# Four-layer float32 transformer with attention and mixture-of-experts feed-forward

A Trainium2 kernel in raw Bass, and a series of changes to it. Each change is traced through the code, then its result is given.

Five engines run their own instruction streams over eight groups of 512 rows, ordered by semaphores, most of whose awaited counts come from `Signal.at`. `run` makes seven looped trips and one last trip, in which layer 0's experts work on one group while the attention phases of the next group are interleaved; the last trip starts layer 1 on group 0. Eight blocks of four steps follow, block 0's first step being already done in the last trip: `pool` scatters rows into per-expert DRAM lists, `sp` loads 128-row tiles of them, `pe`, `act` and `dve` compute each tile, and `pool` gathers the results back. The three lists are first filled from a tile `zeros`, cleared by `pool` and copied out by DMAs that `act` issues. `dve` and `pool` await `zeroed` at the start of the last trip, before layer 1 writes anything into `lists[0]`.

## The inputs

The reference program's inputs, by name, type and shape:

~~~text
x: float32 [32, 128, 128]
ctx_768: float32 [32, 128, 96]
L0_xattn_Wv: float32 [64, 128]
L0_xattn_bv: float32 [64]
L0_xattn_Wt: float32 [64, 96]
L0_xattn_bt: float32 [64]
L0_ffn_router_w: float32 [8, 128]
L0_ffn_actor_w1: float32 [50, 128]
L0_ffn_actor_b1: float32 [50]
L0_ffn_actor_w2: float32 [6, 50]
L0_ffn_actor_b2: float32 [6]
L0_ffn_gate_w: float32 [8, 336, 128]
L0_ffn_up_w: float32 [8, 336, 128]
L0_ffn_down_w: float32 [8, 128, 336]
L1_xattn_Wq: float32 [128, 128]
L1_xattn_bq: float32 [128]
L1_xattn_Wk: float32 [96, 128]
L1_xattn_bk: float32 [128]
L1_xattn_Wv: float32 [96, 128]
L1_xattn_bv: float32 [128]
L1_ffn_Wr: float32 [128, 8]
L1_ffn_W1: float32 [8, 128, 512]
L1_ffn_W2: float32 [8, 512, 128]
L2_xattn_Wq: float32 [128, 128]
L2_xattn_bq: float32 [128]
L2_xattn_Wk: float32 [96, 128]
L2_xattn_bk: float32 [128]
L2_xattn_Wv: float32 [96, 128]
L2_xattn_bv: float32 [128]
L2_xattn_Wo: float32 [128, 128]
L2_xattn_bo: float32 [128]
L2_ffn_gate_W: float32 [8, 128]
L2_ffn_w1_e: float32 [8, 128, 512]
L2_ffn_w3_e: float32 [8, 128, 512]
L2_ffn_w2_e: float32 [8, 512, 128]
L2_ffn_w1_s: float32 [8, 128, 64]
L2_ffn_w3_s: float32 [8, 128, 64]
L2_ffn_w2_s: float32 [8, 64, 128]
L3_xattn_Wq: float32 [128, 128]
L3_xattn_bq: float32 [128]
L3_xattn_Wk: float32 [128, 96]
L3_xattn_bk: float32 [128]
L3_xattn_Wv: float32 [128, 96]
L3_xattn_bv: float32 [128]
L3_xattn_Wo: float32 [128, 128]
L3_xattn_bo: float32 [128]
L3_ffn_Wr: float32 [128, 8]
L3_ffn_br: float32 [8]
L3_ffn_W1: float32 [8, 128, 256]
L3_ffn_b1: float32 [8, 256]
L3_ffn_W2: float32 [8, 256, 128]
L3_ffn_b2: float32 [8, 128]
~~~

## The kernel

This version passes the check below. Parts that the changes do not touch are left out, as marked.

~~~python
from contextlib import ExitStack
import concourse.bass as bass
from concourse import mybir
ALU = mybir.AluOpType
ACT = mybir.ActivationFunctionType
AX = mybir.AxisListType
F32 = mybir.dt.float32
U32 = mybir.dt.uint32
P = 128
GROUPS = 8
T = 4
N = T * P
C = 96
EXPERTS = 8
LAYERS = 4
HEADS, HD = 16, 8
QUADS = T * 4
HID0 = 64
ACTOR, MAX_K = 50, 6
LN_EPS, COS_EPS = 1e-5, 1e-8
GELU_A, GELU_C = 0.7978845608028654, 0.044715
ROWS = [112, 128, 128, 128]
PER_UNIT = [3, 4, 4, 2]
UNITS = [8, 8, 9, 8]
GATED = [True, False, True, False]
CHUNKS = [a * b for a, b in zip(PER_UNIT, UNITS)]
LAG = 2
HRING = 4
BANKS = 4
NORM2 = [7, 7, 24, 24, None]
PRE_LEN = [NORM2[0] + 8, NORM2[1] + 9, NORM2[2] + 9, NORM2[3] + 9, 1]
GATE_SCALE = [0.5, 1.0, 0.25, 1.0]
SHARED_GATE = 0.5 * 0.5 / 8
STEPS = GROUPS // 2
BLOCKS = [(1, 0, None), (1, 4, 1), (2, 0, 1), (2, 4, 2), (3, 0, 2), (3, 4, 3), (4, 0, 3), (4, 4, None)]
MAX_TILES = 40
QUOTA = MAX_TILES // STEPS
SHARED = T
TILES = [(QUOTA if L is not None else 0) + (SHARED if K == 2 else 0) for K, _, L in BLOCKS]
LIST = STEPS * N
ROWS_D = EXPERTS * LIST + MAX_TILES * P
RING = 4
HIDDEN = {1: 512, 2: 512, 3: 256}
TURNS = {2: [0, 1, 2, 5, 6, 7, 8, 9, 10, 11, 12, 27, 28, 29, 30, 31, 32, 33],
         3: [0, 1, 2, 5, 6, 7, 8, 9, 10, 11, 12, 13, 14, 15]}
DEPTH = 4
class Signal:
    def __init__(self, sem, per, credit=0, units=LAYERS + 1, reps=GROUPS):
        self.sem, self.credit = sem, credit
        self.per = [per] * units if isinstance(per, int) else list(per) + [0] * (units - len(per))
        self.base = [reps * sum(self.per[:L]) for L in range(units)]
    def at(self, layer, g, k):
        return g * self.per[layer] + (self.base[layer] + self.credit + k)
def build(nc, d, out):
    with ExitStack() as ctx:
        def sb(name, shape):
            return ctx.enter_context(nc.sbuf_tensor(name, shape, F32))
        def bank(name):
            return ctx.enter_context(nc.psum_tensor(name, [P, N], F32))
        def semaphore(name):
            return ctx.enter_context(nc.semaphore(name))
        signals = []
        def signal(name, per, credit=0, **counted):
            s = Signal(semaphore(name), per, credit, **counted)
            signals.append(s)
            return s
        x = sb("x", [P, GROUPS, T, P])
        const = sb("const", [P, 2 * P + 4 + 64 + MAX_K + 8 + 16 + MAX_TILES])
        ident = const[:, 0:P]
        head_mask = const[:, P:P + 4]
# ... lines 71 to 79 left out
        eps = sb("eps", [P, T])
        wg = {0: sb("wg0", [P, CHUNKS[0], ROWS[0]]), 1: sb("w1_1", [P, CHUNKS[1], P]),
              2: sb("wg2", [P, CHUNKS[2], P])}
        wu = {0: sb("wu0", [P, CHUNKS[0], ROWS[0]]), 2: sb("wu2", [P, CHUNKS[2], P])}
        wd = {0: sb("wd0", [ROWS[0], CHUNKS[0], P]), 1: sb("wd1", [P, CHUNKS[1], P]),
              2: sb("wd2", [P, CHUNKS[2], P])}
        wg[3] = wg[0][:, :, :].rearrange("p c r -> p (c r)")[:, 0:CHUNKS[3] * P] \
            .rearrange("p (c r) -> p c r", r=P)
        wd[3] = wu[0][:, :, :].rearrange("p c r -> p (c r)")[:, 0:CHUNKS[3] * P] \
            .rearrange("p (c r) -> p c r", r=P)
        biases = wg[1][:, 0:CHUNKS[3] + EXPERTS, :].rearrange("p c r -> p (c r)")
        b1_3, b2_3 = biases[:, 0:CHUNKS[3] * P], biases[:, CHUNKS[3] * P:]
        wv0 = sb("wv0", [P, HID0])
# ... lines 93 to 160 left out
        pos_now = ctx.enter_context(nc.sbuf_tensor("pos_now", [P, 2, T], U32))
        pos_back = ctx.enter_context(nc.sbuf_tensor("pos_back", [P, 2, T], U32))
# ... lines 163 to 175 left out
        table = ctx.enter_context(nc.sbuf_tensor("table", [P, 2, 2, MAX_TILES], U32))
# ... lines 177 to 185 left out
        lists = [nc.dram_tensor(f"list{k}", (ROWS_D, P), F32).ap() for k in range(3)]
        up = [bank(f"up{i}") for i in range(BANKS)]
        Y = bank("Y")
        A, B, D = bank("A"), bank("B"), bank("D")
# ... lines 190 to 193 left out
        G, U, TH = up[0:3]
        scores_in = [A4, up[3][:, :].rearrange("p (t d) -> p t d", t=T)]
        YT = Y[:, 0:P]
        XT = Y[:, P:2 * P]
        started = semaphore("started")
        w_loaded = [semaphore(f"w_loaded{L}") for L in range(4)]
        x_loaded = semaphore("x_loaded")
        rest_loaded = semaphore("rest_loaded")
        consts = semaphore("consts")
        alone = semaphore("alone")
        out_done = semaphore("out_done")
        ctx_loaded = semaphore("ctx_loaded")
# ... lines 206 to 265 left out
        zeroed = semaphore("zeroed")
        def tile_signal(name, per, credit=0):
            return signal(name, per, credit, units=len(BLOCKS), reps=STEPS)
        routed = [0 if L is None else QUOTA for _, _, L in BLOCKS]
        pairs = [TILES[b] if BLOCKS[b][2] == 2 else TILES[b] - routed[b] for b in range(len(BLOCKS))]
        def by_slot(name, credit=0):
            return [tile_signal(f"{name}{r}", [16 * len(range(r, n, RING)) for n in routed], credit)
                    for r in range(RING)]
# ... lines 274 to 289 left out
        def up_bank(L, i, which=0):
            return 2 * (i % 2) + which, i // 2
        def done_before(L, i):
            n = i - LAG
            return n // PER_UNIT[L] - 1 if n >= PER_UNIT[L] and n % PER_UNIT[L] == 0 else None
        def slots(L, K):
            chunks = CHUNKS[L] if L is not None else 0
            phases = PRE_LEN[K] if K is not None else 0
            n = max(chunks, phases)
            for s in range(n):
                yield ([i for i in range(chunks) if i * n // chunks == s],
                       [p for p in range(phases) if p * n // phases == s])
        def first_group(eng, pre):
            for p in range(PRE_LEN[0]):
                pre(0, 0, p)
            eng.wait_ge(rest_loaded, 4 * 16)
        def step_slots(b):
            K = BLOCKS[b][0]
# ... lines 308 to 317 left out
        def staged(b, n):
            return [n - a if 0 <= n - a < TILES[b] else None for a in (0, 1, 3, DEPTH)]
        def tile_layer(b, j):
            shared = j >= routed[b]
            return (2 if shared else BLOCKS[b][2]), shared
        def up_of(b, j):
            return G if tile_layer(b, j)[0] == 2 or j % 2 == 0 else U
        def pair(b, j):
            return j if BLOCKS[b][2] == 2 else j - routed[b]
        def run(first, trip, before_block, step, eng):
            first()
            with eng.Fori(0, GROUPS - 1) as i:
                trip(i, 0, i + 1)
            trip(GROUPS - 1, 1, 0)
            for b, (K, g0, L) in enumerate(BLOCKS):
                if b:
                    before_block(b, K, g0, L)
                with eng.Fori(1 if b == 0 else 0, STEPS - 1) as i:
                    step(b, i, K, i + g0, False)
                step(b, STEPS - 1, K, STEPS - 1 + g0, True)
        LN1, LN2 = 0, 1
        block = ctx.enter_context(nc.Block())
        @block.sync
        def _(sp):
            for s in signals:
                if s.credit:
                    sp.sem_inc(s.sem, s.credit)
            sp.dma_start(x[:, 0, :, :], d["x"][0].rearrange("t p d -> p t d")).then_inc(x_loaded, 16)
            sp.dma_start(const[:, :], d["const"]).then_inc(w_loaded[0], 16)
            sp.dma_start(ctxT[0:C, :], d["ctxT"][0]).then_inc(ctx_loaded, 16)
            small = [(wv0[:, :], "wv0"), (wt0[0:C, :], "wt0"), (wt0[C:C + 1, :], "bt0"), (bv0[:, :], "bv0"),
                     (aw1[:, :], "aw1"), (ab1[:, :], "ab1"), (aw2[:, :], "aw2"),
                     (wr[:, :, :], "wr"), (bq[:, :], "bq"), (wq[:, :, :], "wq"),
                     (wk[0:C, :, :], "wk"), (wk[C:C + 1, :, :], "bk"),
                     (wv[0:C, :, :], "wv"), (wv[C:C + 1, :, :], "bv"), (wo[:, :, :], "wo")]
            for dst, name in small:
                sp.dma_start(dst, d[name]).then_inc(w_loaded[0], 16)
            for dst, name in ((ab2[:, :], "ab2"), (bo[:, :, :], "bo"), (br3[:, :], "br3")):
                sp.dma_start(dst, d[name].partition_broadcast(P)).then_inc(w_loaded[0], 16)
            sp.dma_start(wg[0][:, :, :], d["wg0"]).then_inc(rest_loaded, 16)
            sp.dma_start(wu[0][:, :, :], d["wu0"]).then_inc(rest_loaded, 16)
            sp.dma_start(wd[0][:, :, :], d["wd0"]).then_inc(rest_loaded, 16)
            sp.dma_start(x[:, 1:GROUPS, :, :], d["x"][1:GROUPS].rearrange("g t p d -> p g t d")).then_inc(rest_loaded, 16)
            sp.dma_start(wg[1][:, :, :], d["wg1"]).then_inc(w_loaded[1], 16)
            sp.dma_start(wd[1][:, :, :], d["wd1"]).then_inc(w_loaded[1], 16)
            sp.dma_start(wg[2][:, :, :], d["wg2"]).then_inc(w_loaded[2], 16)
            sp.dma_start(wu[2][:, :, :], d["wu2"]).then_inc(w_loaded[2], 16)
            sp.dma_start(wd[2][:, :, :], d["wd2"]).then_inc(w_loaded[2], 16)
            def load_context(g, K0, g0):
                sp.wait_ge(proj.sem, proj.at(K0, g0, proj.per[K0]))
                sp.dma_start(ctxT[0:C, :], d["ctxT"][g]).then_inc(ctx_loaded, 16)
            def trip(g, K, gp):
                if K == 0:
                    load_context(gp, 0, g)
                    return
                load_context(0, 0, GROUPS - 1)
                load_context(1, 1, 0)
                sp.wait_ge(y_ready.sem, y_ready.at(0, GROUPS - 1, EXPERTS))
                sp.dma_start(wg[3], d["wg3"]).then_inc(w_loaded[3], 16)
                sp.dma_start(wd[3], d["wd3"]).then_inc(w_loaded[3], 16)
            def before_block(b, K, g0, L):
                if b == 3:
                    sp.wait_ge(tile_y.sem, tile_y.at(2, STEPS - 1, TILES[2]))
                    sp.dma_start(b1_3, d["b1_3"].partition_broadcast(P)).then_inc(w_loaded[3], 16)
                    sp.dma_start(b2_3, d["b2_3"].partition_broadcast(P)).then_inc(w_loaded[3], 16)
                if L is not None:
                    sp.wait_ge(scattered.sem, scattered.at(BLOCKS[b - 1][0], BLOCKS[b - 1][1] + STEPS - 1, 32 * T))
                    sp.wait_ge(table_done.sem, table_done.at(b, 0, 1))
            def tile_row(b, i, j):
                return sp.value_load(table[0:1, b % 2, 1, bass.ds(i * QUOTA + j, 1)],
                                     min_val=0, max_val=ROWS_D - P)
            def load_tile(b, i, j):
                row = tile_row(b, i, j)
                if j == 0 or j >= RING:
                    sp.wait_ge(xsT_psum.sem, xsT_psum.at(b, i, max(j - RING + 1, 0)))
                sp.dma_start(xs[:, j % RING, :], lists[(b - 1) % 3][bass.ds(row, P), :])\
                    .then_inc(xs_loaded[j % RING].sem, 16)
            def store_tile(b, i, j):
                row = tile_row(b, i, j)
                sp.wait_ge(tile_y_read.sem, tile_y_read.at(b, i, j + 1))
                sp.dma_start(lists[(b - 1) % 3][bass.ds(row, P), :], ys[:, j % RING, :])\
                    .then_inc(y_stored[j % RING].sem, 16)
            def load_next(b, K, g, last):
                if K == 4:
                    sp.wait_ge(combined.sem, combined.at(K, g, 1))
                    sp.dma_start(out[g].rearrange("t p d -> p t d"), x[:, g, :, :]).then_inc(out_done, 16)
                elif not last:
                    load_context(g + 1, K, g)
                elif BLOCKS[b + 1][0] < 4:
                    load_context(BLOCKS[b + 1][1], K, g)
# ... lines 408 to 419 left out
            run(lambda: None, trip, before_block, step, sp)
            sp.wait_ge(out_done, 16 * GROUPS)
        W0_DMAS = 16 * (1 + 15 + 3)
        W_TOTAL = [W0_DMAS, 16 * 2, 16 * 3, 16 * 4]
        @block.tensor
        def _(pe):
            pe.wait_ge(w_loaded[0], W_TOTAL[0])
            pe.wait_ge(x_loaded, 16)
            pe.wait_ge(consts, 4)
            pe.wait_ge(started, 2)
            def transpose_norm(K, g, w):
                pe.wait_ge(xn_done.sem, xn_done.at(K, g, w + 1))
                rows = xn2 if K and w == LN2 else xn
                for t in range(T):
                    mm = pe.transpose(D[:, t * P:(t + 1) * P], rows[:, t, :], ident)
                mm.then_inc(xnT_psum.sem, 1)
            def project(K, g, groups_in):
# ... lines 437 to 461 left out
            def spread_norms(K, g):
                pe.wait_ge(norm_pool.sem, norm_pool.at(K, g, 2))
                pe.matmul(D[:, :], ones[:, :], diag.rearrange("p t d -> p (t d)"), start=True, stop=True)\
                    .then_inc(cos_psum.sem, 1)
# ... lines 466 to 516 left out
            def project_out(K, g):
                pe.wait_ge(aoT_done.sem, aoT_done.at(K, g, T))
                for t in range(T):
                    mm = pe.matmul(A4[:, t, :], aoT[:, t * P:(t + 1) * P], wo[:, K - 2, :], start=True, stop=True)
                mm.then_inc(wo_done.sem, 1)
            def route(K, g):
                pe.wait_ge(xnT_done.sem, xnT_done.at(K, g, LN2 + 1))
                for t in range(T):
                    mm = pe.matmul(B[:, t * EXPERTS:(t + 1) * EXPERTS], xnT[:, t * P:(t + 1) * P], wr[:, K, :],
                                   start=True, stop=True)
                mm.then_inc(logits.sem, 1)
# ... lines 528 to 584 left out
            def up_product(g, i):
                if i == 0:
                    pe.wait_ge(x2T_done.sem, x2T_done.at(0, g, 1))
                for which, w, ready in ((0, wg, g_ready), (1, wu, u_ready)):
                    b, turn = up_bank(0, i, which)
                    pe.wait_ge(up_read[b].sem, up_read[b].at(0, g, turn))
                    pe.matmul(up[b][0:ROWS[0], :], w[0][:, i, :], x2T[:, g % 2, :], start=True, stop=True)\
                        .then_inc(ready.sem, 1)
# ... lines 593 to 602 left out
            def trip(g, K, gp):
                for chunks, phases in slots(0, K):
                    for i in chunks:
                        up_product(g, i)
                        if i >= LAG:
                            down_product(g, i - LAG)
                    for p in phases:
                        pre(K, gp, p)
                for i in range(CHUNKS[0] - LAG, CHUNKS[0]):
                    down_product(g, i)
            def before_block(b, K, g0, L):
                if L is not None:
                    pe.wait_ge(table_done.sem, table_done.at(b, 0, 1))
                for layer, first_block in ((1, 1), (2, 2), (3, 5)):
                    if b == first_block:
                        pe.wait_ge(w_loaded[layer], W_TOTAL[layer])
            def expert_of(b, i, j):
                if tile_layer(b, j)[1]:
                    return EXPERTS
                return pe.value_load(table[0:1, b % 2, 0, bass.ds(i * QUOTA + j, 1)], min_val=0, max_val=EXPERTS - 1)
            def chunk(w, e, n, c):
                return w[:, e * n + c, :]
            def chunks_of(w, e, n):
                if isinstance(e, int):
                    return w[:, e * n:(e + 1) * n, :].rearrange("p c r -> p (c r)")
                return w[:, bass.ds(e * n, n), :].rearrange("p c r -> p (c r)")
            def transpose_rows(b, i, j):
                if j:
                    pe.wait_ge(xsT_done.sem, xsT_done.at(b, i, j))
                else:
                    pe.wait_ge(tile_y_read.sem, tile_y_read.at(b, i, 0))
                pe.wait_ge(xs_loaded[j % RING].sem, xs_loaded[j % RING].at(b, i, 16 * (j // RING + 1)))
                pe.transpose(XT, xs[:, j % RING, :], ident).then_inc(xsT_psum.sem, 1)
            tile_expert = {}
            def tile_up(b, i, j, g):
# ... lines 638 to 653 left out
                if L == 2:
                    pe.matmul(U[:, :], rows, chunks_of(wu[L], e, n), start=True, stop=True).then_inc(tile_u.sem, 1)
            def transpose_hidden(b, i, j):
                L, shared = tile_layer(b, j)
                pe.wait_ge(tile_h.sem, tile_h.at(b, i, j + 1))
                for c in range(HIDDEN[L] // P):
                    mm = pe.transpose(TH[:, c * P:(c + 1) * P], hs[:, j % 2, c * P:(c + 1) * P], ident)
                mm.then_inc(hT_psum.sem, 1)
# ... lines 662 to 696 left out
        def _(act):
            act.wait_ge(w_loaded[0], W_TOTAL[0])
            for K in (1, 2, 3):
                scale = float(P) ** -0.5 if K == 1 else float(HD) ** -0.5
# ... lines 701 to 703 left out
            def evacuate_norm(K, g, w):
                act.wait_ge(xnT_psum.sem, xnT_psum.at(K, g, w + 1))
                act.activation(xnT[:, :], D[:, :], ACT.Copy).then_inc(xnT_done.sem, 1)
                if w == LN2 and K in (0, 2):
                    slot = g % 2 if K == 0 else 0
                    act.activation(x2T[:, slot, :], D[:, :], ACT.Copy).then_inc(x2T_done.sem, 1)
# ... lines 710 to 739 left out
            def evacuate_probs(K, g, q):
                act.wait_ge(probT_psum.sem, probT_psum.at(K, g, q + 1))
                act.activation(probT[:, q % 2, :, :], B4[:, :, :], ACT.Copy).then_inc(probT_act.sem, 1)
# ... lines 743 to 768 left out
            def hidden(g, i):
                rows = ROWS[0]
                b, turn = up_bank(0, i)
                act.wait_ge(g_ready.sem, g_ready.at(0, g, i + 1))
                act.wait_ge(hid_ready.sem, hid_ready.at(0, g, i - 1))
                act.activation(tg[0:rows, i % 2, :], up[b][0:rows, :], ACT.Tanh, scale=0.5)\
                    .then_inc(t_ready.sem, 1)
                b, turn = up_bank(0, i, 1)
                act.wait_ge(u_ready.sem, u_ready.at(0, g, i + 1))
                act.activation(uc[0:rows, i % 2, :], up[b][0:rows, :], ACT.Copy).then_inc(up_read[b].sem, 1)
            def trip(g, K, gp):
                for chunks, phases in slots(0, K):
                    for p in phases:
                        pre(K, gp, p)
                    for i in chunks:
                        hidden(g, i)
            def tile_hidden(b, i, j):
                L, shared = tile_layer(b, j)
                if L == 3:
                    act.wait_ge(tile_b.sem, tile_b.at(b, i, j + 1))
                    act.activation(hs[:, j % 2, 0:HIDDEN[L]], tg[:, j % 2, 0:HIDDEN[L]], ACT.Relu).then_inc(tile_h.sem, 1)
                    return
                act.wait_ge(tile_g.sem, tile_g.at(b, i, j + 1))
                if L == 2:
                    act.activation(tg[:, j % 2, :], G[:, :], ACT.Tanh, scale=0.5).then_inc(tile_t.sem, 1)
                else:
                    act.activation(hs[:, j % 2, :], up_of(b, j)[:, :], ACT.Relu).then_inc(tile_h.sem, 1)
            def step(b, i, K, g, last):
                for turns, phases in step_slots(b):
                    for p in phases:
                        pre(K, g, p)
                    for n in turns:
                        start, up_, hidden_, down = staged(b, n)
                        if hidden_ is not None and tile_layer(b, hidden_)[0] == 2:
                            act.wait_ge(hT_psum.sem, hT_psum.at(b, i, hidden_ + 1))
                            act.activation(hsT[:, hidden_ % 2, :], TH[:, :], ACT.Copy).then_inc(hT_done.sem, 1)
                        if up_ is not None:
                            tile_hidden(b, i, up_)
            act.wait_ge(consts, 4)
            for rows in lists:
                act.dma_start(rows.rearrange("(p r a) d -> p r (a d)", p=P, a=T),
                              zeros.unsqueeze(1).to_broadcast([P, ROWS_D // P // T, N])).then_inc(zeroed, 16)
            run(lambda: first_group(act, pre), trip, lambda *block: None, step, act)
        @block.vector
        def _(dve):
            dve.memset(ctxT[C:C + 1, :], 1.0).then_inc(started, 1)
            dve.wait_ge(started, 2)
            dve.wait_ge(w_loaded[0], W_TOTAL[0])
            dve.wait_ge(x_loaded, 16)
            dve.wait_ge(consts, 4)
            dve.tensor_copy(next_row[:, :], list_start)
            def norm_moments(K, g, w):
                if w == LN1 and K == 1:
                    dve.wait_ge(x_added.sem, x_added.at(0, g, EXPERTS))
                if w == LN1 and K > 1:
                    dve.wait_ge(combined.sem, combined.at(K, g, 1))
                if w == LN2:
                    dve.wait_ge(resid.sem, resid.at(K, g, 1))
                dve.wait_ge(mom_done.sem, mom_done.at(K, g, w))
                dve.sem_inc(alone, 1)
                for t in range(T):
                    ins = dve.bn_stats(stats[:, t, :], x[:, g, t, :])
                ins.then_inc(stats_done.sem, 1)
                dve.wait_ge(stats_done.sem, stats_done.at(K, g, w + 1))
                if True:
                    dve.sem_inc(alone, 1)
# ... lines 835 to 837 left out
            def normalize(K, g, w):
                dve.wait_ge(rstd_done.sem, rstd_done.at(K, g, w + 1))
                rows = xn2 if K and w == LN2 else xn
                if K and w == LN2 and not (K == 1 and isinstance(g, int) and g == 0):
                    dve.wait_ge(scattered.sem, scattered.at(K, g, 0))
                for t in range(T):
                    ins = dve.tensor_scalar(rows[:, t, :], x[:, g, t, :], moments[:, t, 0:1], rstd[:, t:t + 1],
                                            ALU.subtract, ALU.mult)
                ins.then_inc(xn_done.sem, 1)
# ... lines 847 to 871 left out
            def score_max(K, g, q):
                dve.wait_ge(score.sem, score.at(K, g, q + 1))
                dve.tensor_reduce(nmax[:, q % 2, :], scores_in[q % 2], AX.X, ALU.max, negate=True)\
                    .then_inc(nmax_done.sem, 1)
            def evacuate_probs(K, g, q):
                dve.wait_ge(probT_psum.sem, probT_psum.at(K, g, q + 1))
                dve.tensor_copy(probT[:, q % 2, :, :], B4[:, :, :]).then_inc(probT_dve.sem, 1)
            def norm_probs(K, g, q):
                r = slice(T * (q % 2), T * (q % 2) + 4)
                dve.wait_ge(exp_done.sem, exp_done.at(K, g, q + 1))
                dve.reciprocal(rsum[:, r], sums[:, q % 2, :]).then_inc(rsum_done.sem, 1)
                dve.wait_ge(rsum_done.sem, rsum_done.at(K, g, q + 1))
                dve.tensor_tensor(prob[:, q % 2, :, :], prob[:, q % 2, :, :],
                                  rsum[:, r].unsqueeze(2).to_broadcast([P, 4, P]), ALU.mult).then_inc(prob_done.sem, 1)
            def pick_heads(K, g, t):
                dve.wait_ge(av_done.sem, av_done.at(K, g, t + 1))
                if t:
                    dve.wait_ge(aoT_done.sem, aoT_done.at(K, g, t))
                dve.tensor_tensor(ao[:, :, :], D4[:, :, :], head_mask.unsqueeze(2).to_broadcast([P, 4, P]),
                                  ALU.mult).then_inc(ao_done.sem, 1)
                dve.wait_ge(ao_done.sem, ao_done.at(K, g, t + 1))
                dve.tensor_reduce(aoT[:, t * P:(t + 1) * P], ao[:, :, :].rearrange("p i q -> p q i"), AX.X, ALU.add)\
                    .then_inc(aoT_done.sem, 1)
            def add_attention1(K, g):
                dve.wait_ge(av_done.sem, av_done.at(K, g, 1))
                dve.reciprocal(rsum[:, 0:T], sums[:, 0, :]).then_inc(rsum_done.sem, 1)
                dve.wait_ge(rsum_done.sem, rsum_done.at(K, g, 1))
                dve.tensor_tensor(tmp[:, :, :], D4[:, :, :], rsum[:, 0:T].unsqueeze(2).to_broadcast([P, T, P]),
                                  ALU.mult).then_inc(ao_done.sem, 1)
                dve.wait_ge(ao_done.sem, ao_done.at(K, g, 1))
                dve.tensor_tensor(x[:, g, :, :], x[:, g, :, :], tmp[:, :, :], ALU.add).then_inc(resid.sem, 1)
# ... lines 903 to 973 left out
            def find_rows(K, g):
                dve.wait_ge(place_psum.sem, place_psum.at(K, g, 1))
                wide = [P, T, EXPERTS]
                dve.tensor_tensor(place[:, :, :], D[:, 0:T * EXPERTS].rearrange("p (t e) -> p t e", t=T),
                                  next_row[:, :].unsqueeze(1).to_broadcast(wide), ALU.add).then_inc(rstep.sem, 1)
                dve.wait_ge(rstep.sem, rstep.at(K, g, 1))
                dve.tensor_tensor(next_row[:, :], next_row[:, :], D[:, T * EXPERTS:(T + 1) * EXPERTS], ALU.add)\
# ... lines 981 to 995 left out
            def recall(K, g):
                dve.wait_ge(combined.sem, combined.at(K, g, 0))
                dve.tensor_copy(gate_back[:, :, :], routes[:, g, 2:4, :])
                dve.tensor_copy(pos_back[:, :, :], routes[:, g, 0:2, :]).then_inc(recalled.sem, 1)
# ... lines 1000 to 1058 left out
                    dve.scalar_tensor_tensor(out=aa, in0=ath, scalar=1.0, in1=ay, op0=ALU.add, op1=ALU.mult)\
                        .then_inc(act_dve.sem, 1)
                if K == 0 and p == n + 6:
                    find_k(K, g)
                if p == n + (6 if K == 0 else 5):
                    gate_finish(K, g)
                if K and p == n + 6:
                    find_rows(K, g)
            def hidden(g, i):
                rows, (b, turn) = ROWS[0], up_bank(0, i)
                dve.wait_ge(t_ready.sem, t_ready.at(0, g, i + 1))
                dve.scalar_tensor_tensor(out=tg[0:rows, i % 2, :], in0=tg[0:rows, i % 2, :], scalar=1.0,
                                         in1=up[b][0:rows, :], op0=ALU.add, op1=ALU.mult)\
                    .then_inc(up_read[b].sem, 1)
            def weigh_expert(g, e):
                if e == 0:
                    dve.wait_ge(gates_done.sem, gates_done.at(0, g, 1))
                dve.wait_ge(y_ready.sem, y_ready.at(0, g, e + 1))
                dve.wait_ge(x_added.sem, x_added.at(0, g, max(e - 1, 0)))
                dve.tensor_tensor(ytmp[:, e % 2, :, :], Y4[:, :, :],
                                  gates[:, g % 2, :, e].unsqueeze(2).to_broadcast([P, T, P]), ALU.mult)\
                    .then_inc(y_read.sem, 1)
            def trip(g, K, gp):
                if K == 1:
                    dve.wait_ge(zeroed, 16 * len(lists))
                for chunks, phases in slots(0, K):
                    for i in chunks:
                        if done_before(0, i) is not None:
                            weigh_expert(g, done_before(0, i))
                        hidden(g, i)
                    for p in phases:
                        pre(K, gp, p)
                for i in range(CHUNKS[0], CHUNKS[0] + LAG):
                    if done_before(0, i) is not None:
                        weigh_expert(g, done_before(0, i))
                weigh_expert(g, EXPERTS - 1)
            def make_table(b):
                def after(k):
                    dve.wait_ge(tstep.sem, tstep.at(b, 0, k))
                per_list = [P, EXPERTS, 16]
                per_tile = [P, MAX_TILES, EXPERTS]
                dve.wait_ge(pos_done.sem, pos_done.at(BLOCKS[b - 1][0], BLOCKS[b - 1][1] + STEPS - 1, 1))
                dve.tensor_tensor(filled[:, :], next_row[:, :], list_start, ALU.subtract).then_inc(tstep.sem, 1)
                after(1)
                dve.tensor_tensor(tcmp, filled[:, :].unsqueeze(2).to_broadcast(per_list),
                                  tile_start.unsqueeze(1).to_broadcast(per_list), ALU.is_gt).then_inc(tstep.sem, 1)
                after(2)
                dve.tensor_reduce(ntile[:, :], tcmp, AX.X, ALU.add).then_inc(tstep.sem, 1)
                after(3)
                dve.tensor_tensor(ncmp, ntile[:, :].unsqueeze(1).to_broadcast([P, EXPERTS, EXPERTS]),
                                  before, ALU.mult).then_inc(tstep.sem, 1)
                after(4)
# ... lines 1111 to 1113 left out
                after(6)
                dve.tensor_tensor(jcmp, iota_tile.unsqueeze(2).to_broadcast(per_tile),
                                  tend[:, :].unsqueeze(1).to_broadcast(per_tile), ALU.is_ge).then_inc(tstep.sem, 1)
                after(7)
                dve.tensor_tensor(jcmp2, jcmp, ntile[:, :].unsqueeze(1).to_broadcast(per_tile),
                                  ALU.mult).then_inc(tstep.sem, 1)
                after(8)
# ... lines 1121 to 1131 left out
            def before_block(b, K, g0, L):
                if b == 5:
                    dve.wait_ge(w_loaded[3], W_TOTAL[3])
                if K > 1:
                    recall(K, g0)
                if L is not None:
                    make_table(b)
                    dve.tensor_copy(next_row[:, :], list_start)
            expert_of = {}
            def tile_result(b, i, j, g):
# ... lines 1142 to 1150 left out
                if tile_layer(b, j)[0] == 3:
                    dve.tensor_tensor(ys[:, r, :], YT, b2_3[:, bass.ds(expert_of[j] * P, P)], ALU.add).then_inc(tile_y_read.sem, 1)
                    return
                dve.tensor_copy(ys[:, r, :], YT).then_inc(tile_y_read.sem, 1)
            def tile_hidden(b, i, j):
                if tile_layer(b, j)[0] == 3:
                    e = expert_of[j] = dve.value_load(table[0:1, b % 2, 0, bass.ds(i * QUOTA + j, 1)], min_val=0, max_val=EXPERTS - 1)
                    dve.wait_ge(tile_g.sem, tile_g.at(b, i, j + 1))
                    dve.tensor_tensor(tg[:, j % 2, 0:HIDDEN[3]], up_of(b, j)[:, 0:HIDDEN[3]],
                                      b1_3[:, bass.ds(e * HIDDEN[3], HIDDEN[3])], ALU.add).then_inc(tile_b.sem, 1)
                    return
                k = pair(b, j) + 1
                dve.wait_ge(tile_t.sem, tile_t.at(b, i, k))
                dve.scalar_tensor_tensor(out=tg[:, j % 2, :], in0=tg[:, j % 2, :], scalar=1.0, in1=G[:, :],
                                         op0=ALU.add, op1=ALU.mult).then_inc(tile_w.sem, 1)
                dve.wait_ge(tile_w.sem, tile_w.at(b, i, k))
                dve.wait_ge(tile_u.sem, tile_u.at(b, i, k))
                dve.tensor_tensor(hs[:, j % 2, :], tg[:, j % 2, :], U[:, :], ALU.mult).then_inc(tile_h.sem, 1)
            def step(b, i, K, g, last):
                def all_phases(phases):
                    for p in phases:
                        pre(K, g, p)
                        if K > 1 and p == (0 if K == 4 else 3) and not last:
                            recall(K, g + 1)
# ... lines 1175 to 1195 left out
        def _(pool):
            pool.memset(ones[:, :], 1.0)
            pool.memset(half[:, 0:8], -0.5)
            pool.memset(half[:, 8:16], 0.5)
            pool.memset(eps[:, :], LN_EPS).then_inc(consts, 1)
            pool.memset(gt[:, :, :, :], 0.0).then_inc(consts, 1)
            pool.memset(zeros, 0.0).then_inc(consts, 1)
            pool.memset(ytmp[:, :, :, :], 0.0).then_inc(consts, 1)
            pool.wait_ge(consts, 4)
            pool.wait_ge(w_loaded[0], W_TOTAL[0])
            pool.wait_ge(x_loaded, 16)
            def inverse_deviation(K, g, w):
                pool.wait_ge(mom_done.sem, mom_done.at(K, g, w + 1))
                pool.tensor_tensor(vare[:, :], moments[:, :, 1], eps[:, :], ALU.add).then_inc(vare_done.sem, 1)
                pool.wait_ge(vare_done.sem, vare_done.at(K, g, w + 1))
                pool.tensor_tensor(rstd[:, :], vare[:, :], half[:, 0:T], ALU.pow).then_inc(rstd_done.sem, 1)
            def norms(K, g):
                pool.wait_ge(norm_read.sem, norm_read.at(K, g, 1))
                pool.tensor_tensor(norm[:, :], norm2[:, :], half[:, 8:8 + 2 * T], ALU.pow).then_inc(norm_pool.sem, 1)
                pool.wait_ge(norm_pool.sem, norm_pool.at(K, g, 1))
                pool.tensor_tensor(diag, ident.unsqueeze(1).to_broadcast([P, T, P]),
                                   norm[:, T:2 * T].unsqueeze(2).to_broadcast([P, T, P]), ALU.mult)\
                    .then_inc(norm_pool.sem, 1)
            def count_before(K, g):
                full = [P, T, EXPERTS, EXPERTS]
                pool.wait_ge(compared.sem, compared.at(K, g, 1))
                pool.tensor_tensor(eq[:, :, :, :], eq[:, :, :, :], before.unsqueeze(1).to_broadcast(full),
                                   ALU.mult).then_inc(rank_pool.sem, 1)
                pool.wait_ge(rank_pool.sem, rank_pool.at(K, g, 1))
                pool.tensor_tensor(gt[:, :, :, :], gt[:, :, :, :], eq[:, :, :, :], ALU.add)\
                    .then_inc(rank_pool.sem, 1)
            def scatter(K, g, block_list):
                pool.wait_ge(pos_done.sem, pos_done.at(K, g, 1))
                pool.sem_inc(alone, 1)
                for s in range(2):
                    for t in range(T):
                        pool.indirect_dma_start(
                            out=block_list[:, :], in_=xn2[:, t, :], in_offset=None,
                            out_offset=bass.IndirectOffsetOnAxis(ap=pos_now[:, s, t:t + 1], axis=0))\
                            .then_inc(scattered.sem, 16)
            def gather(K, g, block_list):
                pool.wait_ge(recalled.sem, recalled.at(K, g, 1))
                pool.sem_inc(alone, 1)
                for s in range(2):
                    for t in range(T):
                        pool.indirect_dma_start(
                            out=yg[:, s, t, :], in_=block_list[:, :], out_offset=None,
                            in_offset=bass.IndirectOffsetOnAxis(ap=pos_back[:, s, t:t + 1], axis=0))\
                            .then_inc(gathered[s].sem, 16)
            def pre(K, g, p):
# ... lines 1246 to 1252 left out
                if K > 1 and p == 2:
                    pool.wait_ge(xn_done.sem, xn_done.at(K, g, 1))
                    pool.sem_inc(alone, 1)
                    pool.tensor_tensor(x[:, g, :, :], x[:, g, :, :],
                                       bo[:, K - 2, :].unsqueeze(1).to_broadcast([P, T, P]), ALU.add)\
                        .then_inc(bo_done.sem, 1)
                if p == n:
                    inverse_deviation(K, g, LN2)
                if p == n + 3:
                    count_before(K, g)
                if K == 0 and p == n + 4:
                    pool.wait_ge(act1.sem, act1.at(K, g, 1))
                    pool.tensor_tensor(ay2, ay, ay, ALU.mult).then_inc(act_pool.sem, 1)
                    pool.wait_ge(act_dve.sem, act_dve.at(K, g, 1))
                    pool.tensor_tensor(ay2, ay2, ay, ALU.mult).then_inc(act_pool.sem, 1)
            def hidden(g, i):
                rows = ROWS[0]
                for which in (0, 1):
                    b, turn = up_bank(0, i, which)
                    pool.wait_ge(up_read[b].sem, up_read[b].at(0, g, turn + 1))
                pool.tensor_tensor(hid[0:rows, i % HRING, :], tg[0:rows, i % 2, :], uc[0:rows, i % 2, :],
                                   ALU.mult).then_inc(hid_ready.sem, 1)
            def add_expert(g, e):
                pool.wait_ge(y_read.sem, y_read.at(0, g, e + 1))
                pool.wait_ge(x_added.sem, x_added.at(0, g, e))
                pool.sem_inc(alone, 1)
                pool.tensor_tensor(x[:, g, :, :], x[:, g, :, :], ytmp[:, e % 2, :, :], ALU.add)\
                    .then_inc(x_added.sem, 1)
            def trip(g, K, gp):
                if K == 1:
                    pool.wait_ge(zeroed, 16 * len(lists))
                for chunks, phases in slots(0, K):
                    for i in chunks:
                        if done_before(0, i) is not None:
                            add_expert(g, done_before(0, i))
                        hidden(g, i)
                    for p in phases:
                        pre(K, gp, p)
                        if K == 1 and p == NORM2[K] + 7:
                            scatter(K, gp, lists[0])
                for i in range(CHUNKS[0], CHUNKS[0] + LAG):
                    if done_before(0, i) is not None:
                        add_expert(g, done_before(0, i))
                add_expert(g, EXPERTS - 1)
            def before_block(b, K, g0, L):
                if K > 1:
                    if BLOCKS[b - 1][2] is not None:
                        for stored in y_stored:
                            pool.wait_ge(stored.sem, stored.at(b - 1, STEPS - 1, stored.per[b - 1]))
                    gather(K, g0, lists[(b - 2) % 3])
            def step(b, i, K, g, last):
                for turns, phases in step_slots(b):
                    for p in phases:
                        pre(K, g, p)
                        if K > 1 and p == (0 if K == 4 else 3) and not last:
                            gather(K, g + 1, lists[(b - 2) % 3])
                        if K < 4 and p == NORM2[K] + 7:
                            scatter(K, g, lists[b % 3])
            run(lambda: first_group(pool, pre), trip, before_block, step, pool)
def kernel(**inputs):
# ... lines 1313 to 1319 left out
    iota1 = np.broadcast_to(np.arange(1, MAX_K + 1, dtype=np.float32)[None, :], (P, MAX_K))
    spread = lambda row: np.broadcast_to(row.astype(np.float32)[None, :], (P, len(row)))
    list_start, tile_start = spread(np.arange(EXPERTS) * LIST), spread(np.arange(LIST // P) * P)
    iota_tile = spread(np.arange(MAX_TILES))
    e, r0 = EXPERTS, ROWS[0]
    def columns(w):
        return w.transpose(1, 0, 2).reshape(P, -1, P)
    def rows(w):
        return w.reshape(-1, P, P).transpose(1, 0, 2)
    host = {
        "const": np.concatenate([ident, head_mask, before, iota1, np.triu(ident * 0 + 1, 1), list_start,
                                 tile_start, iota_tile], axis=1),
        "x": a["x"].reshape(GROUPS, T, P, P),
        "ctxT": a["ctx_768"].reshape(GROUPS, N, C).transpose(0, 2, 1),
        "wv0": a["L0_xattn_Wv"].T, "wt0": a["L0_xattn_Wt"].T,
        "bt0": a["L0_xattn_bt"].reshape(1, HID0), "bv0": a["L0_xattn_bv"].reshape(HID0, 1),
# ... lines 1336 to 1349 left out
        "wd0": a["L0_ffn_down_w"].reshape(e, P, PER_UNIT[0], r0).transpose(3, 0, 2, 1).reshape(r0, -1, P),
        "wg1": columns(a["L1_ffn_W1"]), "wd1": rows(a["L1_ffn_W2"]),
        "wg2": np.concatenate([columns(a["L2_ffn_w1_e"]), columns(a["L2_ffn_w1_s"])], axis=1),
        "wu2": np.concatenate([columns(a["L2_ffn_w3_e"]), columns(a["L2_ffn_w3_s"])], axis=1),
        "wd2": np.concatenate([rows(a["L2_ffn_w2_e"]), rows(a["L2_ffn_w2_s"])], axis=1),
        "wg3": columns(a["L3_ffn_W1"]), "wd3": rows(a["L3_ffn_W2"]),
        "b1_3": a["L3_ffn_b1"].reshape(-1), "b2_3": a["L3_ffn_b2"].reshape(-1),
    }
    nc = bacc.Bacc("TRN2", target_bir_lowering=False, num_devices=1)
    arrays, dram = {}, {}
    for name, v in host.items():
        arrays[f"in_{name}"] = np.ascontiguousarray(v)
        dram[name] = nc.dram_tensor(f"in_{name}", v.shape, F32, kind="ExternalInput").ap()
    out = nc.dram_tensor("out_0", (GROUPS, T, P, P), F32, kind="ExternalOutput").ap()
    build(nc, dram, out)
    r = run_bass_kernel_spmd(nc, [arrays], core_ids=[0])
    return r.results[0]["out_0"].reshape(GROUPS * T, P, P)
~~~

## The check

Each version is built for the chip and then run in the instruction-level simulator with its race detector on. The run must end, and the outputs must be finite and agree with the reference within bounds. A version can fail by a data race (a PSUM bank conflict among them), a semaphore race, a deadlock, NaN or inf, wrong values, a read of memory that it has not written, or a refusal by the build. The simulator fills memory that was never written with NaN and refuses most reads of bytes that still belong to an earlier tile.

## Change 1, to the kernel above

~~~diff
--- before.py
+++ after.py
@@ -43,6 +43,7 @@
 HIDDEN = {1: 512, 2: 512, 3: 256}
 TURNS = {2: [0, 1, 2, 5, 6, 7, 8, 9, 10, 11, 12, 27, 28, 29, 30, 31, 32, 33],
          3: [0, 1, 2, 5, 6, 7, 8, 9, 10, 11, 12, 13, 14, 15]}
+CLEARED = ROWS_D // P // T // (GROUPS - 1)
 DEPTH = 4
 class Signal:
     def __init__(self, sem, per, credit=0, units=LAYERS + 1, reps=GROUPS):
@@ -369,8 +370,16 @@
             def trip(g, K, gp):
                 if K == 0:
                     load_context(gp, 0, g)
+                    for rows in lists:
+                        sp.dma_start(rows.rearrange("(p r a) d -> p r (a d)", p=P, a=T)[:, bass.ds(g * CLEARED, CLEARED), :],
+                                     zeros.unsqueeze(1).to_broadcast([P, CLEARED, N])).then_inc(zeroed, 16)
                     return
                 load_context(0, 0, GROUPS - 1)
+                sp.dma_start(wg[1][:, :, :], d["wg1"]).then_inc(w_loaded[1], 16)
+                sp.dma_start(wd[1][:, :, :], d["wd1"]).then_inc(w_loaded[1], 16)
+                sp.dma_start(wg[2][:, :, :], d["wg2"]).then_inc(w_loaded[2], 16)
+                sp.dma_start(wu[2][:, :, :], d["wu2"]).then_inc(w_loaded[2], 16)
+                sp.dma_start(wd[2][:, :, :], d["wd2"]).then_inc(w_loaded[2], 16)
                 load_context(1, 1, 0)
                 sp.wait_ge(y_ready.sem, y_ready.at(0, GROUPS - 1, EXPERTS))
                 sp.dma_start(wg[3], d["wg3"]).then_inc(w_loaded[3], 16)
@@ -804,10 +813,6 @@
                             act.activation(hsT[:, hidden_ % 2, :], TH[:, :], ACT.Copy).then_inc(hT_done.sem, 1)
                         if up_ is not None:
                             tile_hidden(b, i, up_)
-            act.wait_ge(consts, 4)
-            for rows in lists:
-                act.dma_start(rows.rearrange("(p r a) d -> p r (a d)", p=P, a=T),
-                              zeros.unsqueeze(1).to_broadcast([P, ROWS_D // P // T, N])).then_inc(zeroed, 16)
             run(lambda: first_group(act, pre), trip, lambda *block: None, step, act)
         @block.vector
         def _(dve):
@@ -1080,7 +1085,7 @@
                     .then_inc(y_read.sem, 1)
             def trip(g, K, gp):
                 if K == 1:
-                    dve.wait_ge(zeroed, 16 * len(lists))
+                    dve.wait_ge(zeroed, 16 * len(lists) * (GROUPS - 1))
                 for chunks, phases in slots(0, K):
                     for i in chunks:
                         if done_before(0, i) is not None:
@@ -1280,7 +1285,7 @@
                     .then_inc(x_added.sem, 1)
             def trip(g, K, gp):
                 if K == 1:
-                    pool.wait_ge(zeroed, 16 * len(lists))
+                    pool.wait_ge(zeroed, 16 * len(lists) * (GROUPS - 1))
                 for chunks, phases in slots(0, K):
                     for i in chunks:
                         if done_before(0, i) is not None:
~~~

The change clears `lists` in slices issued from `sp` during the looped trips, scales both `zeroed` waits, and adds a load of the layer 1 and 2 weights in the last trip. Two things are to be checked: whether no `pe` read of `wg[1]`, `wd[1]`, `wg[2]`, `wu[2]` or `wd[2]` overlaps a load writing it, and whether every slice reads `zeros` while it holds zeros.

`pe.wait_ge(w_loaded[layer], W_TOTAL[layer])` asks for 32 and 48, which the early loads supply alone, so it does not order the repeated loads. `sp` issues those in the last trip, ahead of every `load_tile`. The trips multiply by `w[0]`, and block 0 has no tiles; block 1's first tile must pass `pe.wait_ge(xs_loaded[j % RING].sem, ...)` before it is transposed. Weight loads and `xs` loads both span 128 partitions, hence all 16 engines. The Trainium skill, "DMA: Bandwidth & Descriptors", says a semaphore increment lands only after every earlier write from its engine. The full 16 therefore puts the repeated weights in place before `tile_up` reads them.

`CLEARED` is 21504 // 128 // 4 // 7 = 6, and seven trips cover all 42 rows. The first slice follows the `proj` wait for group 0; `pe`, which projects, starts with `pe.wait_ge(consts, 4)`, and the four increments include `pool.memset(zeros, 0.0)`. `dve` and `pool` then await 16 * 3 * 7 = 336, every slice landed. The looped trips ran beside the clearing in the kernel above too, so their writes miss `zeros`.

Verdict: it passes the check.

Result: the version passed the check.

## Change 2, on top of change 1

~~~diff
--- before.py
+++ after.py
@@ -359,11 +359,7 @@
             sp.dma_start(wu[0][:, :, :], d["wu0"]).then_inc(rest_loaded, 16)
             sp.dma_start(wd[0][:, :, :], d["wd0"]).then_inc(rest_loaded, 16)
             sp.dma_start(x[:, 1:GROUPS, :, :], d["x"][1:GROUPS].rearrange("g t p d -> p g t d")).then_inc(rest_loaded, 16)
-            sp.dma_start(wg[1][:, :, :], d["wg1"]).then_inc(w_loaded[1], 16)
-            sp.dma_start(wd[1][:, :, :], d["wd1"]).then_inc(w_loaded[1], 16)
-            sp.dma_start(wg[2][:, :, :], d["wg2"]).then_inc(w_loaded[2], 16)
-            sp.dma_start(wu[2][:, :, :], d["wu2"]).then_inc(w_loaded[2], 16)
-            sp.dma_start(wd[2][:, :, :], d["wd2"]).then_inc(w_loaded[2], 16)
+            sp.wait_ge(consts, 4)
             def load_context(g, K0, g0):
                 sp.wait_ge(proj.sem, proj.at(K0, g0, proj.per[K0]))
                 sp.dma_start(ctxT[0:C, :], d["ctxT"][g]).then_inc(ctx_loaded, 16)
~~~

The change removes the early loads of the layer 1 and 2 weights, leaving those in the last trip, and makes `sp` wait for `consts` before its trips. Two things are to be checked: whether `consts` reaches 4 without anything `sp` issues after that wait, and whether `w_loaded[1]` and `w_loaded[2]` reach the `W_TOTAL` values before `pe` reads those weights.

`consts` is raised by four `pool` memsets: `eps`, `gt`, `zeros` and `ytmp`, one each. They are among the memsets that open `pool`'s program, ahead of its first wait, so they need nothing from `sp`. What the engines await from `sp` at their start, `w_loaded[0]` and `x_loaded`, and the `rest_loaded` loads are all issued by `sp` before the new line. The wait on 4 passes, and it also puts the clearing of `zeros` ahead of every slice.

The last trip issues two loads on `w_loaded[1]` and three on `w_loaded[2]`, giving 32 and 48. These equal `W_TOTAL[1]` and `W_TOTAL[2]`, so each count needs every load of that layer complete. To reach them `sp` passes `proj` waits for groups 0 to 7 of layer 0; `pe` projects these in `first_group` and the seven looped trips, which use `w[0]`. `pe` awaits 32 in `before_block` at block 1 and 48 at block 2, and block 0 has no tiles. Layer 1 weights are first read in block 1, layer 2 weights in block 2, each behind its count.

Verdict: it passes the check.

Result: the version passed the check.

## Change 3, on top of change 2

~~~diff
--- before.py
+++ after.py
@@ -1281,7 +1281,7 @@
                     .then_inc(x_added.sem, 1)
             def trip(g, K, gp):
                 if K == 1:
-                    pool.wait_ge(zeroed, 16 * len(lists) * (GROUPS - 1))
+                    pool.wait_ge(zeroed, 16 * len(lists))
                 for chunks, phases in slots(0, K):
                     for i in chunks:
                         if done_before(0, i) is not None:
~~~

The change lowers the `zeroed` count that `pool` awaits in the last trip to `16 * len(lists)`, leaving the count in `dve` as it was. Two things are to be checked: whether every `scatter` into `lists[0]` is ordered after all clearing DMAs of that list have landed, and whether `pool` writes no bytes of `zeros` while a clearing DMA may still read them.

In the last trip `pool` calls `hidden(7, 0)` directly after its `zeroed` wait, since slot 0 holds chunk 0 and chunks come before phases. That call awaits `up_read[b].at(0, g, turn + 1)` for bank 0, turn 0 of group 7. Bank 0 is the gate bank of even chunks, and `dve` releases it in its own `hidden(7, 0)` by `.then_inc(up_read[b].sem, 1)`. Before that, `dve` has passed `dve.wait_ge(zeroed, 16 * len(lists) * (GROUPS - 1))`, which is 336, the sum of 21 slices at 16 each. Every `scatter(K, gp, lists[0])` stands later in `pool`'s program, so all slices of the list have landed.

`pool`'s own count of 48 can be met with slices still reading `zeros`. Its next instruction, though, is the wait on `up_read[0]`, so no `pool` write of the last trip starts before `dve` has seen 336. Writes to `hid`, `x` or `rstd` in that trip all come after it. The looped trips are the same as in the version it starts from.

Verdict: it passes the check.

Result: the version passed the check.

## Change 4, on top of change 2

~~~diff
--- before.py
+++ after.py
@@ -1081,7 +1081,7 @@
                     .then_inc(y_read.sem, 1)
             def trip(g, K, gp):
                 if K == 1:
-                    dve.wait_ge(zeroed, 16 * len(lists) * (GROUPS - 1))
+                    dve.wait_ge(zeroed, 16 * len(lists))
                 for chunks, phases in slots(0, K):
                     for i in chunks:
                         if done_before(0, i) is not None:
~~~

The change lowers the `zeroed` count that `dve` awaits in the last trip to `16 * len(lists)`, leaving the count in `pool` as it was. Two things are to be checked: whether every `scatter` into `lists[0]` follows the full clearing of that list, and whether `dve` writes no bytes of `zeros` while a clearing DMA may still read them.

`pool` keeps `pool.wait_ge(zeroed, 16 * len(lists) * (GROUPS - 1))`, 336, the sum of 3 slices in each of 7 trips at 16 each. Every `scatter` into `lists[0]` stands after it in `pool`'s program, first in the last trip and then in the steps of blocks 0 and 3. Each one therefore follows the complete clearing.

`dve` may now enter the last trip at 48. Its `hidden(7, 0)` and `hidden(7, 1)` write `tg`; from chunk 2 on, `act` awaits `hid_ready.at(0, g, i - 1)`, a product that `pool` makes after 336, and `dve` awaits `act`'s `t_ready`. `weigh_expert` starts at chunk 5, behind that. In the phases, `norm_moments(1, 0, LN1)` writes `stats` and `moments`, and `normalize(1, 0, LN1)` then awaits `rstd_done`, which `pool` also raises after 336. So, as far as the printed lines show, only `tg`, `stats` and `moments` can be written early. The looped trips rewrite those three without any `zeroed` wait, in the kernel above beside its clearing DMAs as well, so they are not bytes of `zeros`.

Verdict: it passes the check.

Result: the version passed the check.

## Change 5, to the kernel above

~~~diff
--- before.py
+++ after.py
@@ -1280,7 +1280,7 @@
                     .then_inc(x_added.sem, 1)
             def trip(g, K, gp):
                 if K == 1:
-                    pool.wait_ge(zeroed, 16 * len(lists))
+                    pool.wait_ge(zeroed, 16 * len(lists) * (GROUPS - 1))
                 for chunks, phases in slots(0, K):
                     for i in chunks:
                         if done_before(0, i) is not None:
~~~

The change multiplies the `zeroed` count that `pool` awaits in the last trip by `GROUPS - 1`. Two things are to be checked: whether every `scatter` into `lists[0]` is ordered after the clearing DMA of that list has landed, and whether the DMAs issued by `act` can bring `zeroed` to the count that `pool` awaits.

`act` clears each list by one DMA that adds 16 to `zeroed`, three in all. `pool`'s `scatter` calls stand after its `zeroed` wait in program order, and any count of 48 or more includes the complete DMA of `lists[0]`. No scatter can come ahead of the clearing.

The three DMAs bring `zeroed` to 3 * 16 = 48. The new line asks for 16 * 3 * (8 - 1) = 336, seven times that, while `act` issues its loop once, ahead of `run`, and not once per trip. `pool` therefore halts at the top of the last trip. It does not execute `inverse_deviation(1, 0, LN1)`, so `dve` waits for `rstd_done` in `normalize(1, 0, LN1)`. `xn_done` is not raised, and `pe` halts in `transpose_norm(1, 0, 0)` and issues no later up product. `act` cannot pass `hidden(7, 2)`, which awaits `g_ready` from `pe` and `hid_ready` from `pool`, and `sp` waits in `load_context(1, 1, 0)` for a `proj` count of layer 1. Every engine is parked, and the kernel cannot end.

Verdict: it deadlocks.

Result: the version deadlocked.

~~~text
DeadlockException: Deadlock detected!
simulate(): machine quiescent with 30 timeline(s) still parked — deadlock:
  core 0 I-121: parked on SemWait { wait: SyncWait { sync_type: semaphore, id: 111, ant_name: Some("proj"), wait_mode: sem_ge_imm, wait_value: Some(19), wait_reg: None }, receive_overhead_ns: 0 }
  core 0 I-15206: parked on SemWait { wait: SyncWait { sync_type: semaphore, id: 153, ant_name: Some("g_ready"), wait_mode: sem_ge_imm, wait_value: Some(171), wait_reg: None }, receive_overhead_ns: 4 }
  core 0 I-17642: parked on SemWait { wait: SyncWait { sync_type: semaphore, id: 117, ant_name: Some("rstd_done"), wait_mode: sem_ge_imm, wait_value: Some(17), wait_reg: None }, receive_overhead_ns: 7 }
[cut]
~~~
